# Earlier loading and splitting of the first expert weight and the output biases, and a one-pass quartic reciprocal square root

A Trainium2 kernel in raw Bass, reviewed for correctness before it was run.

## The reference

~~~python
import numpy as np
import jax
import jax.numpy as jnp
def _softmax(x, axis=-1):
    return jax.nn.softmax(x, axis=axis)
def _gelu(x):
    return jax.nn.gelu(x, approximate=True)
def _silu(x):
    return jax.nn.silu(x)
def _sigmoid(x):
    return jax.nn.sigmoid(x)
def _layernorm(x, axis=-1, eps=1e-05):
    m = jnp.mean(x, axis=axis, keepdims=True)
    v = jnp.var(x, axis=axis, keepdims=True)
    return (x - m) / jnp.sqrt(v + eps)
def _scatter_add(tgt, idx, src, axis=0):
    return tgt.at[idx].add(src)
def _segment_sum(src, seg, n):
    return jax.ops.segment_sum(src, seg, n)
kernel_name = 'mk_seq_postln_d1_jaxref_r8_83b021'
def setup_inputs(seed: int=0):
    np.random.seed(seed)
    _w = jnp.asarray
    def _L0_attn_setup():
        import jax, jax.numpy as jnp
        import numpy as np
        B, S, D = (4, 256, 128)
        def _xavier(key, shape):
            bound = float(np.sqrt(6.0 / (shape[0] + shape[1])))
            return jax.random.uniform(key, shape, dtype=jnp.float32, minval=-bound, maxval=bound)
        key = jax.random.key(seed)
        k0, k1, k2, k3 = jax.random.split(key, 4)
        return {'embeddings': jax.random.normal(k0, (B, S, D), dtype=jnp.float32), 'W_Q': _xavier(k1, (D, D)), 'W_K': _xavier(k2, (D, D)), 'W_V': _xavier(k3, (D, D))}
    _L0_attn_in = _L0_attn_setup()
    def _L0_ffn_setup():
        import jax, jax.numpy as jnp
        import numpy as np
        TOP_K = 2
        TEMP = 0.9
        EPS = 1e-05
        B, S, D, F, E = (2, 256, 128, 512, 8)
        def _moe_forward(x, gate_w, gate_b, w1, b1, w2, b2, ln_g, ln_b):
            logits = (x @ gate_w + gate_b) / TEMP
            topk_vals, topk_idx = jax.lax.top_k(logits, TOP_K)
            keep = jax.nn.one_hot(topk_idx, E, dtype=jnp.bool_).any(-2)
            masked = jnp.where(keep, logits, -jnp.inf)
            gate_probs = jax.nn.softmax(masked, axis=-1)
            h = jnp.einsum('bsd,edf->bsef', x, w1) + b1
            h = jax.nn.gelu(h, approximate=False)
            expert_out = jnp.einsum('bsef,efd->bsed', h, w2) + b2
            out = jnp.einsum('bse,bsed->bsd', gate_probs, expert_out)
            mu = out.mean(-1, keepdims=True)
            var = out.var(-1, keepdims=True)
            out = (out - mu) / jnp.sqrt(var + EPS) * ln_g + ln_b
            return out
        key = jax.random.key(seed)
        ks = jax.random.split(key, 4)
        scale_in = 1.0 / np.sqrt(D)
        scale_ff = 1.0 / np.sqrt(F)
        return {'x': jax.random.normal(ks[0], (B, S, D), jnp.float32), 'gate_w': jax.random.normal(ks[1], (D, E), jnp.float32) * scale_in, 'gate_b': jnp.zeros((E,), jnp.float32), 'w1': jax.random.normal(ks[2], (E, D, F), jnp.float32) * scale_in, 'b1': jnp.zeros((E, F), jnp.float32), 'w2': jax.random.normal(ks[3], (E, F, D), jnp.float32) * scale_ff, 'b2': jnp.zeros((E, D), jnp.float32), 'ln_g': jnp.ones((D,), jnp.float32), 'ln_b': jnp.zeros((D,), jnp.float32)}
    _L0_ffn_in = _L0_ffn_setup()
    _d = {'L0_attn_embeddings': _L0_attn_in['embeddings'], 'L0_attn_W_Q': _L0_attn_in['W_Q'], 'L0_attn_W_K': _L0_attn_in['W_K'], 'L0_attn_W_V': _L0_attn_in['W_V'], 'L0_ffn_gate_w': _L0_ffn_in['gate_w'], 'L0_ffn_gate_b': _L0_ffn_in['gate_b'], 'L0_ffn_w1': _L0_ffn_in['w1'], 'L0_ffn_b1': _L0_ffn_in['b1'], 'L0_ffn_w2': _L0_ffn_in['w2'], 'L0_ffn_b2': _L0_ffn_in['b2'], 'L0_ffn_ln_g': _L0_ffn_in['ln_g'], 'L0_ffn_ln_b': _L0_ffn_in['ln_b']}
    _x0 = _d['L0_attn_embeddings']
    _d['L0_attn_embeddings'] = jax.random.normal(jax.random.fold_in(jax.random.key(seed), 1), (8, 512, 128), dtype=_x0.dtype)
    del _x0
    return _d
def reference(L0_attn_embeddings, L0_attn_W_Q, L0_attn_W_K, L0_attn_W_V, L0_ffn_gate_w, L0_ffn_gate_b, L0_ffn_w1, L0_ffn_b1, L0_ffn_w2, L0_ffn_b2, L0_ffn_ln_g, L0_ffn_ln_b):
    def _L0_attn_ref(embeddings, W_Q, W_K, W_V):
        import jax, jax.numpy as jnp
        import numpy as np
        B, S, D = (4, 256, 128)
        def _xavier(key, shape):
            bound = float(np.sqrt(6.0 / (shape[0] + shape[1])))
            return jax.random.uniform(key, shape, dtype=jnp.float32, minval=-bound, maxval=bound)
        _, seq_len, d = embeddings.shape
        Q = embeddings @ W_Q
        K = embeddings @ W_K
        V = embeddings @ W_V
        scale = 1.0 / jnp.sqrt(jnp.float32(d))
        scores = jnp.einsum('bqd,bkd->bqk', Q, K) * scale
        causal = jnp.tril(jnp.ones((seq_len, seq_len), dtype=bool))
        scores = jnp.where(causal[None, :, :], scores, -jnp.inf)
        probs = jax.nn.softmax(scores, axis=-1)
        return jnp.einsum('bqk,bkd->bqd', probs, V)
    def _L0_ffn_ref(x, gate_w, gate_b, w1, b1, w2, b2, ln_g, ln_b):
        import jax, jax.numpy as jnp
        import numpy as np
        TOP_K = 2
        TEMP = 0.9
        EPS = 1e-05
        B, S, D, F, E = (2, 256, 128, 512, 8)
        def _moe_forward(x, gate_w, gate_b, w1, b1, w2, b2, ln_g, ln_b):
            logits = (x @ gate_w + gate_b) / TEMP
            topk_vals, topk_idx = jax.lax.top_k(logits, TOP_K)
            keep = jax.nn.one_hot(topk_idx, E, dtype=jnp.bool_).any(-2)
            masked = jnp.where(keep, logits, -jnp.inf)
            gate_probs = jax.nn.softmax(masked, axis=-1)
            h = jnp.einsum('bsd,edf->bsef', x, w1) + b1
            h = jax.nn.gelu(h, approximate=False)
            expert_out = jnp.einsum('bsef,efd->bsed', h, w2) + b2
            out = jnp.einsum('bse,bsed->bsd', gate_probs, expert_out)
            mu = out.mean(-1, keepdims=True)
            var = out.var(-1, keepdims=True)
            out = (out - mu) / jnp.sqrt(var + EPS) * ln_g + ln_b
            return out
        return _moe_forward(x, gate_w, gate_b, w1, b1, w2, b2, ln_g, ln_b)
    x = L0_attn_embeddings
    x = _layernorm(x + _L0_attn_ref(x, L0_attn_W_Q, L0_attn_W_K, L0_attn_W_V), axis=-1)
    x = _layernorm(x + _L0_ffn_ref(x, L0_ffn_gate_w, L0_ffn_gate_b, L0_ffn_w1, L0_ffn_b1, L0_ffn_w2, L0_ffn_b2, L0_ffn_ln_g, L0_ffn_ln_b), axis=-1)
    return x
_drawn_inputs = setup_inputs
def setup_inputs(seed=0):
    import zlib
    import numpy as np
    out = dict(_drawn_inputs(seed))
    spreads = {'L0_ffn_gate_b': (0.0, 0.1),
     'L0_ffn_b1': (0.0, 0.1),
     'L0_ffn_b2': (0.0, 0.1),
     'L0_ffn_ln_g': (1.0, 0.2),
     'L0_ffn_ln_b': (0.0, 0.1)}
    factors = {}
    for name, (base, spread) in spreads.items():
        noise = np.random.default_rng([zlib.crc32(name.encode()), seed]).standard_normal(out[name].shape)
        drawn = base * np.exp(spread * noise) if base else spread * noise
        out[name] = jnp.asarray(drawn.astype(out[name].dtype))
    for name, factor in factors.items():
        out[name] = (out[name] * factor).astype(out[name].dtype)
    return out
~~~

## The kernel before

This version passed the check below.

Parts that the change does not touch are left out, as marked.

~~~python
from contextlib import ExitStack
import concourse.bass as bass
from concourse import mybir
F32 = mybir.dt.float32
F16 = mybir.dt.float16
BF16 = mybir.dt.bfloat16
I32 = mybir.dt.int32
U32 = mybir.dt.uint32
U8 = mybir.dt.uint8
ALU = mybir.AluOpType
ACT = mybir.ActivationFunctionType
AX = mybir.AxisListType
P = 128
GROUPS = (5, 3)
UNROLL = 12
LAG = 3
AHEAD = 3
PAUSE = 200
TEMPERATURE = 0.9
EPS = 1e-5
BSCALE = 64.0
MASKED = -1e30
RSQRT_MAGIC = float(0x5F3759DF)
def moe_block(nc, emb, W_Q, W_K, W_V, gate_w, gate_b, w1, b1, w2, b2, ln_g, ln_b, out):
    B, S, D = emb.shape
    E, _, F = w1.shape
    TB = S // P
    NT = B * TB
    N = NT * P
    FC = F // P
    TOPK = 2
    SCALE = float(D) ** -0.5
    G = len(GROUPS)
    assert D == P and TB == 4 and sum(GROUPS) == B and E == 8 and G == 2
    group_b0 = [sum(GROUPS[:g]) for g in range(G)]
    group_tiles = [nb * TB * TOPK + E - 1 for nb in GROUPS]
    group_first = [sum(group_tiles[:g]) for g in range(G)]
    region = [nb * S + P for nb in GROUPS]
    region_0 = [sum(region[h] * E + (E - 1) * P for h in range(g)) for g in range(G)]
    SLOTS = sum(region[g] * E + (E - 1) * P for g in range(G))
    J = sum(group_tiles)
    MOST_TILES = max(group_tiles)
    BODIES = -(-J // UNROLL)
    LAST = J - (BODIES - 1) * UNROLL
    BOUND = group_first[1] // UNROLL
    BLOCKS = 2 * E - 1
    ROW = D + 2
    GATE, BACK = D, D + 1
    slots = nc.dram_tensor("slots", [SLOTS, ROW], F32, kind="Internal").ap()
    returned = nc.dram_tensor("returned", [TOPK * N + G * BLOCKS * P, D], F32, kind="Internal").ap()
    ctx = ExitStack()
    with ctx:
        def sb(name, shape, dt=F32):
            return ctx.enter_context(nc.sbuf_tensor(name, shape, dt))
        def sem(name):
            return ctx.enter_context(nc.semaphore(name))
# ... lines 57 to 68 left out
        tile_row = sb("tile_row", [1, G, MOST_TILES])
        x = sb("x", [P, NT, D])
        wq, wk, wv = (sb(n, [P, D]) for n in ("wq", "wk", "wv"))
        wqkT = sb("wqkT", [P, 2 * D])
        mqk = sb("mqk", [P, D])
        xT = sb("xT", [P, S])
        gT = sb("gT", [P, S])
        v = sb("v", [P, TB, D])
        OFF = [P * i * (i + 1) // 2 for i in range(TB + 1)]
        probs = sb("probs", [P, OFF[TB]])
        probsT = sb("probsT", [P, OFF[TB]])
        negmax = sb("negmax", [P, NT])
        rowsum = sb("rowsum", [P, NT])
        rinv = sb("rinv", [P, TB])
        z = sb("z", [P, TB, D])
        stats = sb("stats", [P, TB, 6])
        moments = sb("moments", [P, TB, 2])
        rstd, shift = sb("rstd", [P, TB]), sb("shift", [P, TB])
        var, square = sb("var", [P, TB]), sb("square", [P, TB])
        xnT = sb("xnT", [P, S])
        rows = sb("rows", [P, TOPK, NT, ROW])
        gw = sb("gw", [P, E])
        gb = sb("gb", [P, E])
        lng = sb("lng", [P, D])
        lnb = sb("lnb", [P, D])
        logits = sb("logits", [P, TB, E])
        top = sb("top", [P, TB, E])
        topi = sb("topi", [P, TB, E], U32)
        gap = sb("gap", [P, NT])
        egap = sb("egap", [P, NT])
        chosen = sb("chosen", [P, 2, TOPK, TB, E], F16)
        both = sb("both", [P, 2, TB + 1, E], F16)
        running = sb("running", [P, 2, E])
# ... lines 102 to 119 left out
        BLOCK = B1 + 4 * FC
        experts = sb("experts", [P, E, BLOCK], U8)
        LO = 32
# ... lines 123 to 126 left out
        XT_RING, H_RING, Y_RING = 4, 6, 16
        slot_x = sb("slot_x", [P, UNROLL, ROW])
        slot_back = sb("slot_back", [P, J], U32)
        slot_xT = sb("slot_xT", [P, XT_RING, 2 * P], F16)
        h = sb("h", [P, H_RING, F])
        y = sb("y", [P, Y_RING, D])
        SETS = []
        for g, nb in enumerate(GROUPS):
            t0, m = group_b0[g] * TB, nb * TB // 2
            SETS += [(t0, t0 + m, g), (t0 + m, t0 + 2 * m, g)]
        pair = sb("pair", [P, TOPK, NT, D])
        w1_loaded_to = pair[:, 0, :, :].rearrange("p (e c) d -> p e (c d)", e=E)
        sum_stats = sb("sum_stats", [P, NT, 6])
        sum_moments = sb("sum_moments", [P, NT, 2])
        sum_var, sum_tmp = sb("sum_var", [P, NT]), sb("sum_tmp", [P, NT])
        sum_rstd, sum_shift = sb("sum_rstd", [P, NT]), sb("sum_shift", [P, NT])
        bank = [ctx.enter_context(nc.psum_tensor(f"bank{i}", [P, 512], F32)) for i in range(8)]
        A0, A1, S01, S2, S3, T0, T1, O = bank
        score = [S01[:, 0:P], S01[:, P:3 * P], S2[:, 0:3 * P], S3[:, 0:4 * P]]
        psT, psH, psY = (A0, O), (S01, S2, S3), (T0, T1, A1)
        prefix_psum = A1[:, P:P + (TB + 1) * E]
        const_ready = sem("const_ready")
        ones_ready = sem("ones_ready")
        w_loaded = sem("w_loaded")
        gate_loaded, b1_loaded = sem("gate_loaded"), sem("b1_loaded")
        small_loaded = sem("small_loaded")
        x_loaded = [sem(f"x_loaded{b}") for b in range(B)]
        w1_loaded, ew_loaded = [sem(f"w1_loaded{k}") for k in range(E)], sem("ew_loaded")
        w1_hi_ready, w1_split = sem("w1_hi_ready"), sem("w1_split")
        wT_psum, wT_ready = sem("wT_psum"), sem("wT_ready")
# ... lines 157 to 189 left out
        NCONST, FIRST_CONST = 15 + len(SETS), 4
        UNITS = 3
        UNIT = [(0, 1), (2,), (3,)]
# ... lines 193 to 201 left out
        def returns_of(g):
            end = group_first[g] + group_tiles[g]
            return [16 * len(range(s, end, Y_RING)) for s in range(Y_RING)]
        LOAD_AT = group_first[1] + 18
        FINAL_AT = group_first[1] + 12
        UNITS_A_TILE = 2
        EARLY_TILES, LATE_TILES = (SETS[n][1] - SETS[n][0] for n in (0, 2))
        LATE_ACT = LATE_TILES // 4 * 2
        NORM_AT = ((0, 0, FINAL_AT + 7), (1, 0, FINAL_AT + 13), (0, 1, FINAL_AT + 19))
        @block.sync
        def _(sp):
            emb_t = emb.rearrange("b (t p) d -> b p t d", p=P)
            def load_x(b):
                sp.dma_start(x[:, b * TB:(b + 1) * TB, :], emb_t[b]).then_inc(x_loaded[b], 16)
            def copy_rows(b):
                tiles = slice(b * TB, (b + 1) * TB)
                sp.wait_ge(xn_split, b + 1)
                sp.dma_start(rows[:, 1, tiles, 0:D], rows[:, 0, tiles, 0:D]).then_inc(rows_copied[b], 16)
            def fill_pads(g, e, at):
                sp.dma_start(slots[bass.ds(at, P), :], empty[:, g * BLOCKS + e, :]).then_inc(padded_out[g], 16)
            def pad_rows(g):
                _, at = nc.values_load_multi_w_load_instructions(
                    pad_at[0:1, g, :], engines=[mybir.EngineType.SP], min_val=0, max_val=SLOTS - P,
                    skip_runtime_bounds_check_because="a region has room for a tile behind its last row")
                return at
            def tile_rows(first, n):
                _, at = nc.values_load_multi_w_load_instructions(
                    row_of[0:1, bass.ds(first, n)], engines=[mybir.EngineType.SP], min_val=0, max_val=SLOTS - P,
                    skip_runtime_bounds_check_because="table_link() computes a tile's first row")
                return at
            def load_slots(s, at):
                sp.dma_start(slot_x[:, s, :], slots[bass.ds(at, P), :]).then_inc(slot_loaded[s], 16)
            def load_pair(n):
                t0, t1, _ = SETS[n]
                for k in range(TOPK):
                    sp.dma_start(pair[:, k, t0:t1, :],
                                 returned[k * N + t0 * P:k * N + t1 * P, :].rearrange("(p t) d -> p t d", p=P)).then_inc(pair_loaded[n], 16)
            load_x(0)
            sp.dma_start(wq[:], W_Q).then_inc(w_loaded, 16)
            sp.dma_start(wk[:], W_K).then_inc(w_loaded, 16)
            sp.dma_start(wv[:], W_V).then_inc(w_loaded, 16)
            load_x(1)
            sp.dma_start(b1_rows[:], b1.rearrange("e (c p) -> (e c) p", p=P)).then_inc(b1_loaded, 16)
            sp.dma_start(gw[:], gate_w).then_inc(gate_loaded, 16)
            sp.dma_start(gb[:], gate_b.rearrange("(a e) -> a e", a=1).broadcast_to([P, E])).then_inc(gate_loaded, 16)
            load_x(2)
            for r in (0, LO):
                sp.dma_start(bias_f[r:r + E, :], b2).then_inc(bias_loaded, 16)
            for b in range(3, B):
                load_x(b)
            for row, src in ((lng, ln_g), (lnb, ln_b)):
                sp.dma_start(row[:], src.rearrange("(a e) -> a e", a=1).broadcast_to([P, D])).then_inc(small_loaded, 16)
            for e in range(E):
                sp.dma_start(w1_loaded_to[:, e, :], w1[e]).then_inc(w1_loaded[e], 16)
            for e in range(E):
                sp.dma_start(experts[:, e, W2:HOT].bitcast(F32).rearrange("p (c d) -> p c d", c=FC),
                             w2[e].rearrange("(c p) d -> p c d", p=P)).then_inc(ew_loaded, 16)
            sp.wait_ge(const_ready, NCONST)
            for g in range(G):
                first = region_0[g] + region[g] * E
                sp.dma_start(slots[first:first + (E - 1) * P, :].rearrange("(j p) w -> p j w", p=P),
                             empty[:, g * BLOCKS + E:(g + 1) * BLOCKS, :]).then_inc(emptied, 16)
            for b in range(group_b0[1]):
                copy_rows(b)
            copy_rows(group_b0[1])
            sp.wait_ge(numbers_ready, 1)
            for e, at in enumerate(pad_rows(0)):
                fill_pads(0, e, at)
# ... lines 270 to 278 left out
            def body(i, pads=()):
                tiles = LAST if isinstance(i, int) and i == BODIES - 1 else UNROLL
                at = tile_rows(i * UNROLL, tiles)
                for s in range(tiles):
# ... lines 283 to 291 left out
                    if isinstance(i, int):
                        for n, (t0, t1, g) in enumerate(SETS):
                            if g == 0 and j == LOAD_AT + 2 * n:
                                if n == 0:
# ... lines 296 to 304 left out
            for r, done in enumerate(returns_of(1)):
                sp.wait_ge(y_returned[r], done)
            for n, (t0, t1, g) in enumerate(SETS):
                if g == 1:
                    load_pair(n)
            out_p = out.rearrange("b (t p) d -> p (b t) d", p=P)
            for n, (t0, t1, _) in enumerate(SETS):
                sp.wait_ge(res_ready[n], (t1 - t0) // 2)
                sp.dma_start(out_p[:, t0:t1, :], pair[:, 1, t0:t1, :]).then_inc(stored, 16)
            sp.wait_ge(stored, 16 * len(SETS))
        @block.tensor
        def _(pe):
# ... lines 317 to 340 left out
            def transpose_probs(b, u):
                bk = (T0, T1, T0)[u]
                pe.wait_ge(probs_ready, b * UNITS + (u + 1))
                if u == 2:
                    pe.wait_ge(pT_ready, b * UNITS + 1)
                elif u == 0 and b:
                    pe.wait_ge(pT_ready, b * UNITS)
                o0 = OFF[UNIT[u][0]]
# ... lines 349 to 366 left out
            def transpose_xn(b):
                pe.wait_ge(xn_ready, b + 1)
                if b:
                    pe.wait_ge(logits_read, b)
                    pe.wait_ge(route_read, b)
                else:
                    pe.wait_ge(b1_ready, 1)
                for t in range(TB):
# ... lines 375 to 383 left out
            def prefix_sums(b):
# ... lines 385 to 391 left out
                m.then_inc(route_psum, 1)
            def step(b):
                if b < B - 1:
                    transpose_x(b + 1)
# ... lines 396 to 426 left out
            for b in range(B):
                step(b)
            pe.wait_ge(ew_loaded, 16 * E)
            pe.wait_ge(w1_split, E)
# ... lines 431 to 457 left out
            def contract(j, s, at):
                pe.wait_ge(h_ready, j + 1)
                if not isinstance(j, int) or j > 2:
                    pe.wait_ge(y_ready, j - 2)
                elif j == 2:
                    pe.wait_ge(route_read, B)
                o = psY[s % 3][:, 0:D]
# ... lines 465 to 474 left out
            def body(i, first=False, last=False):
                tiles = LAST if last else UNROLL
                at = expert_blocks(i * UNROLL, tiles + LAG)
                for s in range(tiles):
# ... lines 479 to 504 left out
        def _(act):
# ... lines 506 to 518 left out
            def normalise_x(b):
                act.wait_ge(rstd_ready, b + 1)
                for t in range(TB):
                    m = nc.scalar.activation(xn(b * TB + t), z[:, t, :], ACT.Identity, bias=shift[:, t:t + 1], scale=rstd[:, t:t + 1])
                m.then_inc(xn_ready, 1)
            def take_xn_hi(b):
                act.wait_ge(xn_ready, b + 1)
                nc.scalar.activation(xn_half(b, 0), x[:, b * TB:(b + 1) * TB, :], ACT.Copy).then_inc(xn_hi_ready, 1)
            def take_w1_hi(k):
                act.wait_ge(w1_loaded[k], 16)
                nc.scalar.activation(part(W1_HI, W1_LO, F16)[:, k, :], w1_loaded_to[:, k, :], ACT.Copy, scale=BSCALE).then_inc(w1_hi_ready, 1)
            def exponentials(b):
                for u in range(UNITS):
# ... lines 532 to 542 left out
                act.wait_ge(gap_ready, b + 1)
                nc.scalar.activation(egap[:, tiles], gap[:, tiles], ACT.Tanh, scale=0.5 / TEMPERATURE).then_inc(egap_ready, 1)
            def step(b):
                if b < B - 1:
                    copy_xT(b + 1)
                copy_probsT(b, 0)
                copy_probsT(b, 1)
                if b < B - 1:
                    copy_g(b + 1)
                if b > 1:
                    gate_tanh(b - 2)
                copy_probsT(b, 2)
                if b:
                    normalise_x(b - 1)
                if b < B - 1:
                    copy_v(b + 1)
                if b:
                    take_xn_hi(b - 1)
                    copy_xnT(b - 1)
                take_w1_hi(b)
                if b < B - 1:
                    exponentials(b + 1)
            act.wait_ge(ones_ready, 1)
            nc.scalar.activation(egap[:, 0:1], ones[:, 0:1], ACT.Exp)
            act.wait_ge(wT_psum, 1)
            nc.scalar.activation(wqkT[:], A1[:, 0:2 * P], ACT.Copy).then_inc(wT_ready, 1)
            act.wait_ge(m_psum, 1)
            nc.scalar.activation(mqk[:], A1[:, 2 * P:3 * P], ACT.Copy, scale=SCALE).then_inc(m_ready, 1)
            copy_xT(0)
            copy_g(0)
            copy_v(0)
            exponentials(0)
            for b in range(B):
                step(b)
            def expert_blocks(first, n):
                _, e = nc.values_load_multi_w_load_instructions(expert_of[0:1, bass.ds(first, n)],
                                                                engines=[mybir.EngineType.Activation], min_val=0, max_val=(E - 1) * BLOCK,
                                                                skip_runtime_bounds_check_because="table_link() computes 0 .. E - 1 blocks")
                return e
            def gelu(j, s, at):
                act.wait_ge(h_psum, j + 1)
                for c in range(FC):
                    cols = slice(c * P, (c + 1) * P)
                    m = nc.scalar.activation(h[:, s % H_RING, cols], psH[s % 3][:, cols], ACT.Gelu,
                                             bias=part_of(at, B1 + 4 * c, B1 + 4 * (c + 1), F32), scale=1.0 / BSCALE)
                m.then_inc(h_ready, 1)
            def normalise(n, second, first, end):
                t0 = SETS[n][0]
                act.wait_ge(moments_ready[n], second + 1)
                for t in range(t0 + first, t0 + end, 2):
                    for k in (t, t + 1):
                        m = nc.scalar.activation(pair[:, 1, k, :], pair[:, 0, k, :], ACT.Identity,
                                                 bias=sum_shift[:, k:k + 1], scale=sum_rstd[:, k:k + 1])
                    m.then_inc(res_ready[n] if second else normed[n], 1)
            def body(i, first=False, last=False):
                tiles = LAST if last else UNROLL
                blocks = expert_blocks(LAG + i * UNROLL, tiles)
                for s in range(tiles):
# ... lines 601 to 631 left out
        def _(dve):
# ... lines 633 to 635 left out
                    dve.wait_ge(scores_psum, b * UNITS + (u + 1))
                    for i in UNIT[u]:
                        m = vec.reduce_max(negmax[:, b * TB + i:b * TB + i + 1], score[i], AX.X, negate=True)
                    m.then_inc(negmax_ready, 1)
            def residual(b):
                dve.wait_ge(attn_psum, b + 1)
                vec.reciprocal(rinv[:], rowsum[:, b * TB:(b + 1) * TB])
                dve.drain()
                if b:
                    dve.wait_ge(xn_ready, b)
                for t in range(TB):
                    m = vec.scalar_tensor_tensor(out=z[:, t, :], in0=O[:, t * P:(t + 1) * P], scalar=rinv[:, t:t + 1],
                                                 in1=x[:, b * TB + t, :], op0=ALU.mult, op1=ALU.add)
                m.then_inc(attn_read, 1)
            def rsqrt_step(i, r, variance, tmp):
                if i == 0:
                    vec.tensor_scalar(r.bitcast(I32), variance.bitcast(I32), -0.5, RSQRT_MAGIC, ALU.mult, ALU.add)
                elif i in (1, 5):
                    vec.tensor_tensor(tmp, r, r, ALU.mult)
                elif i == 2:
                    vec.tensor_tensor(tmp, tmp, variance, ALU.mult)
                elif i == 3:
                    vec.scalar_tensor_tensor(out=tmp, in0=tmp, scalar=-10.0 / 3.0, in1=tmp, op0=ALU.add, op1=ALU.mult)
                elif i == 4:
                    vec.scalar_tensor_tensor(out=r, in0=tmp, scalar=5.0, in1=r, op0=ALU.add, op1=ALU.mult)
                elif i == 6:
                    vec.scalar_tensor_tensor(out=tmp, in0=tmp, scalar=-0.5 * 0.375 ** 3, in1=variance, op0=ALU.mult, op1=ALU.mult)
                else:
                    vec.scalar_tensor_tensor(out=r, in0=tmp, scalar=1.5 * 0.375, in1=r, op0=ALU.add, op1=ALU.mult)
            def take_xn_lo(b):
                dve.wait_ge(xn_hi_ready, b + 1)
                vec.tensor_tensor(xn_half(b, 1), x[:, b * TB:(b + 1) * TB, :], xn_half(b, 0), ALU.subtract).then_inc(xn_split, 1)
            def take_w1_lo(k):
                dve.wait_ge(w1_hi_ready, k + 1)
                vec.scalar_tensor_tensor(out=part(W1_LO, W2, F16)[:, k, :], in0=w1_loaded_to[:, k, :], scalar=BSCALE,
                                         in1=part(W1_HI, W1_LO, F16)[:, k, :], op0=ALU.mult, op1=ALU.subtract).then_inc(w1_split, 1)
            def add_ln_b(b):
                x1 = x[:, b * TB:(b + 1) * TB, :]
                vec.tensor_tensor(x1, x1, lnb[:].rearrange("p (a d) -> p a d", a=1).broadcast_to([P, TB, D]), ALU.add)
            def norm_and_choose(b, norm=True, choose=True):
                c = b - 1
                ctiles, buf = slice(c * TB, (c + 1) * TB), c % 2
                if choose:
# ... lines 679 to 683 left out
                if choose:
                    dve.wait_ge(logits_psum, b)
                    vec.tensor_tensor(logits[:], A1[:, 0:TB * E].rearrange("p (t e) -> p t e", t=TB),
                                      gb[:].rearrange("p (a e) -> p a e", a=1).broadcast_to([P, TB, E]), ALU.add).then_inc(logits_read, 1)
                dve.drain()
                if norm:
                    for t in range(TB):
                        vec.bn_aggr(moments[:, t, :], stats[:, t, :])
                if choose:
                    for t in range(TB):
                        vec.max(top[:, t, :], logits[:, t, :])
                dve.drain()
                if norm:
                    vec.tensor_scalar(var[:].rearrange("p (t a) -> p t a", a=1), moments[:, :, 1:2], EPS, None, ALU.add)
                if choose:
                    for t in range(TB):
                        vec.max_index(topi[:, t, :], top[:, t, :], logits[:, t, :])
                    vec.tensor_tensor(gap[:, ctiles].rearrange("p (t a) -> p t a", a=1), top[:, :, 1:2], top[:, :, 0:1],
                                      ALU.subtract).then_inc(gap_ready, 1)
                dve.drain()
                if norm:
                    rsqrt_step(0, rstd[:], var[:], square[:])
                if choose:
                    for k in range(TOPK):
                        vec.tensor_tensor(chosen[:, buf, k, :, :],
                                          expert_id[:].rearrange("p (a e) -> p a e", a=1).broadcast_to([P, TB, E]),
                                          topi[:, :, k:k + 1].broadcast_to([P, TB, E]), ALU.is_equal)
                if norm:
                    dve.drain()
                    rsqrt_step(1, rstd[:], var[:], square[:])
                if choose:
                    if not norm:
                        dve.drain()
                    vec.tensor_tensor(both[:, buf, 0:TB, :], chosen[:, buf, 0, :, :], chosen[:, buf, 1, :, :], ALU.add).then_inc(both_ready, 1)
                if norm:
                    for i in range(2, 8):
                        dve.drain()
                        rsqrt_step(i, rstd[:], var[:], square[:])
                    dve.drain()
                    vec.scalar_tensor_tensor(out=shift[:].rearrange("p (t a) -> p t a", a=1), in0=moments[:, :, 0:1], scalar=-1.0,
                                             in1=rstd[:].rearrange("p (t a) -> p t a", a=1), op0=ALU.mult, op1=ALU.mult).then_inc(rstd_ready, 1)
            ROUTE_LINKS = 4
            def route_link(b, q):
                g = 0 if b < group_b0[1] else 1
                tiles, buf = slice(b * TB, (b + 1) * TB), b % 2
                so_far = first_place[:, g, :] if b == group_b0[g] else running[:, buf, :]
                if q == 0:
                    dve.wait_ge(route_psum, b + 1)
                    vec.tensor_tensor(place[:].rearrange("p (t e) -> p t e", e=E),
                                      prefix_psum[:, 0:TB * E].rearrange("p (t e) -> p t e", e=E),
                                      so_far.rearrange("p (a e) -> p a e", a=1).broadcast_to([P, TB, E]), ALU.add)
                    vec.tensor_tensor(running[:, 1 - buf, :], prefix_psum[:, TB * E:], so_far, ALU.add).then_inc(route_read, 1)
                elif q == 1:
                    vec.tensor_tensor(picked_place[:], place[:].rearrange("p (a m) -> p a m", a=1).broadcast_to([P, TOPK, TB * E]),
                                      chosen[:, buf, :, :, :].rearrange("p k t e -> p k (t e)"), ALU.mult)
                elif q == 2:
                    vec.tensor_reduce(slot_f[:], picked_place[:].rearrange("p k (t e) -> p (k t) e", e=E), AX.X, ALU.add)
                    dve.wait_ge(egap_ready, b + 1)
                    vec.tensor_scalar(rows[:, 0, tiles, GATE], egap[:, tiles], -0.5, 0.5, ALU.mult, ALU.add)
                else:
                    vec.tensor_copy(slot_of[:, b, :], slot_f[:])
                    vec.tensor_scalar(rows[:, 1, tiles, GATE], egap[:, tiles], 0.5, 0.5, ALU.mult, ALU.add).then_inc(dispatch_ready, 1)
            TABLE_LINKS = 8
            def table_link(g, q):
# ... lines 748 to 750 left out
                if q == 0:
                    vec.tensor_tensor(count[:], done, first_place[0:1, g, :], ALU.subtract)
                    vec.tensor_copy(pad_at[:, g, :], done)
                elif q == 1:
                    vec.tensor_scalar(padded_i[:], count[:], float(P - 1), None, ALU.add)
                elif q == 2:
                    vec.tensor_scalar(padded_i[:], padded_i[:], -P, None, ALU.bitwise_and)
                elif q == 3:
                    vec.tensor_copy(padded[:], padded_i[:])
                elif q == 4:
                    vec.tensor_tensor_scan(ends[:], ones[0:1, :], padded[:], 0.0, ALU.mult, ALU.add)
                    vec.tensor_scalar(skip[:], padded[:], -1.0, float(region[g]), ALU.mult, ALU.add)
                elif q == 5:
                    vec.tensor_tensor(passed[:, 0:nt, :],
                                      tile_start[:, 0:nt].rearrange("p (t a) -> p t a", a=1).broadcast_to([1, nt, E]),
                                      ends[:].rearrange(by_tile, a=1).broadcast_to([1, nt, E]), ALU.is_ge)
                elif q == 6:
                    vec.tensor_reduce(passed_n[:, 0:nt], passed[:, 0:nt, :], AX.X, ALU.add)
                    vec.tensor_tensor(skipped[:, 0:nt, :], passed[:, 0:nt, :],
                                      skip[:].rearrange(by_tile, a=1).broadcast_to([1, nt, E]), ALU.mult)
                else:
                    vec.tensor_scalar(expert_of[:, LAG + j0:LAG + j0 + nt], passed_n[:, 0:nt], float(E - 1), float(BLOCK), ALU.min, ALU.mult)
                    vec.tensor_reduce(skipped_n[:, 0:nt], skipped[:, 0:nt, :], AX.X, ALU.add)
                    dve.drain()
                    vec.tensor_tensor(row_of[:, j0:j0 + nt], skipped_n[:, 0:nt], tile_row[:, g, 0:nt], ALU.add).then_inc(numbers_ready, 1)
            def step(b):
                if b > 1:
                    for q in range(ROUTE_LINKS):
                        route_link(b - 2, q)
                        dve.drain()
                    if b - 2 == group_b0[1] - 1:
                        for q in range(TABLE_LINKS):
                            table_link(0, q)
                            dve.drain()
                residual(b)
                if b < B - 1:
                    maxima(b + 1)
                norm_and_choose(b, choose=b > 0)
                take_w1_lo(b)
            def split_biases():
                dve.wait_ge(bias_loaded, 32)
                low = slice(LO, LO + E)
                vec.tensor_scalar(bias_f[low, :], bias_f[low, :], BSCALE, None, ALU.mult).then_inc(bias_ready, 1)
                vec.tensor_scalar(bias[0:E, :], bias_f[0:E, :], BSCALE, None, ALU.mult).then_inc(bias_ready, 1)
                dve.wait_ge(bias_ready, 2)
                vec.tensor_copy(bias_t[low, :], bias_f[low, :]).then_inc(bias_ready, 1)
                dve.wait_ge(bias_ready, 3)
                vec.tensor_tensor(bias[low, :], bias_f[low, :], bias_t[low, :], ALU.subtract).then_inc(bias_ready, 2)
            vec.memset(both[:], 0.0)
            vec.memset(ones[:], 1.0).then_inc(ones_ready, 1)
            dve.wait_ge(ones_ready, 1)
            maxima(0)
            dve.wait_ge(b1_psum, 1)
            vec.tensor_copy(part(B1, BLOCK, F32), A1[:, 0:E * FC].rearrange("p (e c) -> p e c", e=E)).then_inc(b1_ready, 1)
            step(0)
            dve.wait_ge(gate_loaded, 32)
            dve.wait_ge(const_ready, NCONST)
            step(1)
            split_biases()
            for b in range(2, B):
                step(b)
            def copy_slots(j):
                dve.wait_ge(slotT_psum, j + 1)
                vec.tensor_copy(slot_back[:, j:j + 1], slot_x[:, j % UNROLL, BACK:ROW])
                vec.tensor_copy(slot_xT[:, j % XT_RING, :], psT[j % 2][:].bitcast(F16)[:, 0:2 * P]).then_inc(slotT_ready, 1)
            def weigh(j):
                dve.wait_ge(y_psum, j + 1)
                if j >= Y_RING:
                    dve.wait_ge(y_returned[j % Y_RING], 16 * (j // Y_RING))
                vec.tensor_scalar(y[:, j % Y_RING, :], psY[j % 3][:, 0:D], slot_x[:, j % UNROLL, GATE:BACK], None, ALU.mult).then_inc(y_ready, 1)
            def set_stats(n, first, end):
                t0 = SETS[n][0]
                for t in range(t0 + first, t0 + end):
                    vec.bn_stats(sum_stats[:, t, :], pair[:, 0, t, :])
            def set_moments(n):
                t0, t1, _ = SETS[n]
                for t in range(t0, t1):
                    vec.bn_aggr(sum_moments[:, t, :], sum_stats[:, t, :])
            def set_rstd(n, third):
                t0, t1, _ = SETS[n]
                rstd_, var_, tmp_ = sum_rstd[:, t0:t1], sum_var[:, t0:t1], sum_tmp[:, t0:t1]
                one = "p (t a) -> p t a"
                if third == 0:
                    vec.tensor_scalar(var_.rearrange(one, a=1), sum_moments[:, t0:t1, 1:2], EPS, None, ALU.add)
                    dve.drain()
                for q in ((0, 1), (2, 3, 4), (5, 6, 7))[third]:
                    rsqrt_step(q, rstd_, var_, tmp_)
                    dve.drain()
                if third == 2:
                    vec.scalar_tensor_tensor(out=sum_shift[:, t0:t1].rearrange(one, a=1), in0=sum_moments[:, t0:t1, 0:1],
                                             scalar=-1.0, in1=sum_rstd[:, t0:t1].rearrange(one, a=1),
                                             op0=ALU.mult, op1=ALU.mult).then_inc(moments_ready[n], 1)
            def times_ln_g(n, first, end):
                t0 = SETS[n][0]
                z_ = pair[:, 1, t0 + first:t0 + end, :]
                vec.tensor_tensor(z_, z_, lng[:].rearrange("p (a d) -> p a d", a=1).broadcast_to([P, end - first, D]), ALU.mult)
            def plus_residual(n, first, end):
                t0 = SETS[n][0]
                tiles = slice(t0 + first, t0 + end)
                vec.tensor_tensor(pair[:, 0, tiles, :], pair[:, 1, tiles, :], x[:, tiles, :], ALU.add)
            ADD, HEAD, REST = 2, 9, 13
            EARLY_UNITS = 2 * (ADD + HEAD + REST)
            def add_pair(n, first, end):
                tiles = slice(SETS[n][0] + first, SETS[n][0] + end)
                vec.tensor_tensor(pair[:, 0, tiles, :], pair[:, 0, tiles, :], pair[:, 1, tiles, :], ALU.add)
            def early_unit(u):
                half = EARLY_TILES // 2
                dve.drain()
                second = u >= 2 * (ADD + HEAD)
                n, q = divmod(u - 2 * (ADD + HEAD), REST) if second else divmod(u, ADD + HEAD)
                if not second and q < ADD:
                    if q == 0:
                        dve.wait_ge(pair_loaded[n], 16 * TOPK)
                    add_pair(n, q * half, (q + 1) * half)
                elif second and q < 4:
                    first, end = ((0, half), (half, EARLY_TILES))[q % 2]
                    if q < 2:
                        dve.wait_ge(normed[n], -(-end // 2))
                        times_ln_g(n, first, end)
                    else:
                        plus_residual(n, first, end)
                else:
                    q -= 4 if second else ADD
                    if q < 5:
                        set_stats(n, EARLY_TILES * q // 5, EARLY_TILES * (q + 1) // 5)
                    elif q == 5:
                        set_moments(n)
                    else:
                        set_rstd(n, q - 6)
            def moments_of(n):
# ... lines 881 to 883 left out
                dve.drain()
                for third in range(3):
                    set_rstd(n, third)
            def gain_and_residual(n):
                dve.wait_ge(normed[n], LATE_TILES // 2)
# ... lines 889 to 892 left out
            def late_sets():
                dve.drain()
                dve.wait_ge(pair_loaded[2], 16 * TOPK)
                t0, t1, _ = SETS[2]
                vec.tensor_tensor(pair[:, 0, t0:t1, :], pair[:, 0, t0:t1, :], pair[:, 1, t0:t1, :], ALU.add)
                dve.drain()
                moments_of(2)
# ... lines 900 to 905 left out
                dve.drain()
                t0, t1, _ = SETS[3]
                for t in range(t0 + LATE_ACT, t1):
                    m = vec.tensor_scalar(pair[:, 1, t, :], pair[:, 0, t, :], sum_rstd[:, t:t + 1], sum_shift[:, t:t + 1],
                                          ALU.mult, ALU.add)
                m.then_inc(res_ready[3], (LATE_TILES - LATE_ACT) // 2)
            LN_B_AT = 24
# ... lines 913 to 944 left out
        def _(pool):
# ... lines 946 to 965 left out
            for k in range(G):
                g_.iota(first_place[:, k, :], [[region[k], E]], base=region_0[k], **small).then_inc(const_ready if k else made, 1)
            for k in range(G):
                g_.iota(tile_row[:, k, :], [[P, MOST_TILES]], base=region_0[k], **small).then_inc(const_ready if k else made, 1)
            for t0, t1, _ in SETS:
                g_.iota(rows[:, :, t0:t1, BACK], [[N, TOPK], [1, t1 - t0]], base=t0 * P, channel_multiplier=t1 - t0,
                        allow_small_or_imprecise_dtypes=True).then_inc(const_ready, 1)
            g_.memset(expert_of[:], 0).then_inc(const_ready, 1)
# ... lines 974 to 985 left out
            RETURNS_AHEAD = 3
# ... lines 987 to 989 left out
            def dispatch(b, t):
                for k in range(TOPK):
                    pause((b * TB + t) * TOPK + k + 1 + (RETURNS_AHEAD if b == B - 1 else 0))
                    c = k * TB + t
                    g_.indirect_dma_start(slots, bass.IndirectOffsetOnAxis(ap=slot_of[:, b, c:c + 1], axis=0),
                                          rows[:, k, b * TB + t, :], None).then_inc(dispatched[0 if b < group_b0[1] else 1], 16)
            def give_back(j):
                if j < J - 4:
                    pause(NT * TOPK + j + 1 if j >= RETURNS_AHEAD else NT * TOPK - TB * TOPK + j + 1)
                pool.wait_ge(y_ready, j + 1)
                g_.indirect_dma_start(returned, bass.IndirectOffsetOnAxis(ap=slot_back[:, j:j + 1], axis=0),
                                      y[:, j % Y_RING, :], None).then_inc(y_returned[j % Y_RING], 16)
            def add_pair(n):
                t0, t1, _ = SETS[n]
                pool.wait_ge(pair_loaded[n], 16 * TOPK)
                g_.tensor_tensor(pair[:, 0, t0:t1, :], pair[:, 0, t0:t1, :], pair[:, 1, t0:t1, :], ALU.add).then_inc(added[n], 1)
            for b in range(B):
                if b == B - 1:
# ... lines 1008 to 1016 left out
_INS = ["L0_attn_embeddings", "L0_attn_W_Q", "L0_attn_W_K", "L0_attn_W_V", "L0_ffn_gate_w", "L0_ffn_gate_b",
        "L0_ffn_w1", "L0_ffn_b1", "L0_ffn_w2", "L0_ffn_b2", "L0_ffn_ln_g", "L0_ffn_ln_b"]
def kernel(**inputs):
# ... lines 1020 to 1025 left out
    for name in _INS:
        a = _np.ascontiguousarray(inputs[name])
        arrays[f"in_{name}_dram"] = a
        args.append(nc.dram_tensor(f"in_{name}_dram", a.shape, _mybir.dt.from_np(a.dtype), kind="ExternalInput").ap())
    shape = arrays["in_L0_attn_embeddings_dram"].shape
    args.append(nc.dram_tensor("out_0_dram", shape, _mybir.dt.float32, kind="ExternalOutput").ap())
# ... lines 1032 to 1035 left out
~~~

## The change

The change moves the expert `w1` loads near the front of the sync queue. It spreads their high/low fp16 split over the idle time of ScalarE and VectorE around the first attention batch, instead of doing one expert per batch step. The split of `b2` also moves to the front of the VectorE program, so the later steps carry only attention, norm and routing work. The reciprocal square root keeps its bit-trick seed but replaces two correction rounds with one factored quartic, which shortens the chain of dependent, drained VectorE instructions.

~~~diff
--- before.py
+++ after.py
@@ -20,8 +20,9 @@
 EPS = 1e-5
 BSCALE = 64.0
 MASKED = -1e30
 RSQRT_MAGIC = float(0x5F3759DF)
+QUARTIC = (0.7233632580081846, -3.0692217589170276, 2.7563912133421797, -0.6537088515563995, 0.8934708139898944)
 def moe_block(nc, emb, W_Q, W_K, W_V, gate_w, gate_b, w1, b1, w2, b2, ln_g, ln_b, out):
     B, S, D = emb.shape
     E, _, F = w1.shape
     TB = S // P
@@ -83,9 +84,9 @@
         z = sb("z", [P, TB, D])
         stats = sb("stats", [P, TB, 6])
         moments = sb("moments", [P, TB, 2])
         rstd, shift = sb("rstd", [P, TB]), sb("shift", [P, TB])
-        var, square = sb("var", [P, TB]), sb("square", [P, TB])
+        var, square, square2 = sb("var", [P, TB]), sb("square", [P, TB]), sb("square2", [P, TB])
         xnT = sb("xnT", [P, S])
         rows = sb("rows", [P, TOPK, NT, ROW])
         gw = sb("gw", [P, E])
         gb = sb("gb", [P, E])
@@ -137,9 +138,9 @@
         pair = sb("pair", [P, TOPK, NT, D])
         w1_loaded_to = pair[:, 0, :, :].rearrange("p (e c) d -> p e (c d)", e=E)
         sum_stats = sb("sum_stats", [P, NT, 6])
         sum_moments = sb("sum_moments", [P, NT, 2])
-        sum_var, sum_tmp = sb("sum_var", [P, NT]), sb("sum_tmp", [P, NT])
+        sum_var, sum_tmp, sum_tmp2 = (sb(n, [P, NT]) for n in ("sum_var", "sum_tmp", "sum_tmp2"))
         sum_rstd, sum_shift = sb("sum_rstd", [P, NT]), sb("sum_shift", [P, NT])
         bank = [ctx.enter_context(nc.psum_tensor(f"bank{i}", [P, 512], F32)) for i in range(8)]
         A0, A1, S01, S2, S3, T0, T1, O = bank
         score = [S01[:, 0:P], S01[:, P:3 * P], S2[:, 0:3 * P], S3[:, 0:4 * P]]
@@ -212,8 +213,10 @@
         def _(sp):
             emb_t = emb.rearrange("b (t p) d -> b p t d", p=P)
             def load_x(b):
                 sp.dma_start(x[:, b * TB:(b + 1) * TB, :], emb_t[b]).then_inc(x_loaded[b], 16)
+            def load_w1(k):
+                sp.dma_start(w1_loaded_to[:, k, :], w1[k]).then_inc(w1_loaded[k], 16)
             def copy_rows(b):
                 tiles = slice(b * TB, (b + 1) * TB)
                 sp.wait_ge(xn_split, b + 1)
                 sp.dma_start(rows[:, 1, tiles, 0:D], rows[:, 0, tiles, 0:D]).then_inc(rows_copied[b], 16)
@@ -239,21 +242,25 @@
             load_x(0)
             sp.dma_start(wq[:], W_Q).then_inc(w_loaded, 16)
             sp.dma_start(wk[:], W_K).then_inc(w_loaded, 16)
             sp.dma_start(wv[:], W_V).then_inc(w_loaded, 16)
+            for k in range(3):
+                load_w1(k)
             load_x(1)
+            for k in range(3, 5):
+                load_w1(k)
             sp.dma_start(b1_rows[:], b1.rearrange("e (c p) -> (e c) p", p=P)).then_inc(b1_loaded, 16)
             sp.dma_start(gw[:], gate_w).then_inc(gate_loaded, 16)
             sp.dma_start(gb[:], gate_b.rearrange("(a e) -> a e", a=1).broadcast_to([P, E])).then_inc(gate_loaded, 16)
-            load_x(2)
             for r in (0, LO):
                 sp.dma_start(bias_f[r:r + E, :], b2).then_inc(bias_loaded, 16)
+            for k in range(5, E):
+                load_w1(k)
+            load_x(2)
             for b in range(3, B):
                 load_x(b)
             for row, src in ((lng, ln_g), (lnb, ln_b)):
                 sp.dma_start(row[:], src.rearrange("(a e) -> a e", a=1).broadcast_to([P, D])).then_inc(small_loaded, 16)
-            for e in range(E):
-                sp.dma_start(w1_loaded_to[:, e, :], w1[e]).then_inc(w1_loaded[e], 16)
             for e in range(E):
                 sp.dma_start(experts[:, e, W2:HOT].bitcast(F32).rearrange("p (c d) -> p c d", c=FC),
                              w2[e].rearrange("(c p) d -> p c d", p=P)).then_inc(ew_loaded, 16)
             sp.wait_ge(const_ready, NCONST)
@@ -553,14 +560,16 @@
                     gate_tanh(b - 2)
                 copy_probsT(b, 2)
                 if b:
                     normalise_x(b - 1)
+                else:
+                    for k in range(5, E):
+                        take_w1_hi(k)
                 if b < B - 1:
                     copy_v(b + 1)
                 if b:
                     take_xn_hi(b - 1)
                     copy_xnT(b - 1)
-                take_w1_hi(b)
                 if b < B - 1:
                     exponentials(b + 1)
             act.wait_ge(ones_ready, 1)
             nc.scalar.activation(egap[:, 0:1], ones[:, 0:1], ACT.Exp)
@@ -569,9 +578,13 @@
             act.wait_ge(m_psum, 1)
             nc.scalar.activation(mqk[:], A1[:, 2 * P:3 * P], ACT.Copy, scale=SCALE).then_inc(m_ready, 1)
             copy_xT(0)
             copy_g(0)
+            for k in range(3):
+                take_w1_hi(k)
             copy_v(0)
+            for k in range(3, 5):
+                take_w1_hi(k)
             exponentials(0)
             for b in range(B):
                 step(b)
             def expert_blocks(first, n):
@@ -646,23 +659,22 @@
                 for t in range(TB):
                     m = vec.scalar_tensor_tensor(out=z[:, t, :], in0=O[:, t * P:(t + 1) * P], scalar=rinv[:, t:t + 1],
                                                  in1=x[:, b * TB + t, :], op0=ALU.mult, op1=ALU.add)
                 m.then_inc(attn_read, 1)
-            def rsqrt_step(i, r, variance, tmp):
+            def rsqrt_step(i, r, variance, tmp, tmp2):
                 if i == 0:
                     vec.tensor_scalar(r.bitcast(I32), variance.bitcast(I32), -0.5, RSQRT_MAGIC, ALU.mult, ALU.add)
-                elif i in (1, 5):
+                elif i == 1:
                     vec.tensor_tensor(tmp, r, r, ALU.mult)
                 elif i == 2:
-                    vec.tensor_tensor(tmp, tmp, variance, ALU.mult)
+                    vec.scalar_tensor_tensor(out=tmp, in0=tmp, scalar=QUARTIC[0], in1=variance, op0=ALU.mult, op1=ALU.mult)
                 elif i == 3:
-                    vec.scalar_tensor_tensor(out=tmp, in0=tmp, scalar=-10.0 / 3.0, in1=tmp, op0=ALU.add, op1=ALU.mult)
+                    vec.scalar_tensor_tensor(out=tmp2, in0=tmp, scalar=QUARTIC[3], in1=tmp, op0=ALU.add, op1=ALU.mult)
+                    vec.scalar_tensor_tensor(out=tmp, in0=tmp, scalar=QUARTIC[1], in1=tmp, op0=ALU.add, op1=ALU.mult)
                 elif i == 4:
-                    vec.scalar_tensor_tensor(out=r, in0=tmp, scalar=5.0, in1=r, op0=ALU.add, op1=ALU.mult)
-                elif i == 6:
-                    vec.scalar_tensor_tensor(out=tmp, in0=tmp, scalar=-0.5 * 0.375 ** 3, in1=variance, op0=ALU.mult, op1=ALU.mult)
+                    vec.scalar_tensor_tensor(out=r, in0=tmp, scalar=QUARTIC[2], in1=r, op0=ALU.add, op1=ALU.mult)
                 else:
-                    vec.scalar_tensor_tensor(out=r, in0=tmp, scalar=1.5 * 0.375, in1=r, op0=ALU.add, op1=ALU.mult)
+                    vec.scalar_tensor_tensor(out=r, in0=tmp2, scalar=QUARTIC[4], in1=r, op0=ALU.add, op1=ALU.mult)
             def take_xn_lo(b):
                 dve.wait_ge(xn_hi_ready, b + 1)
                 vec.tensor_tensor(xn_half(b, 1), x[:, b * TB:(b + 1) * TB, :], xn_half(b, 0), ALU.subtract).then_inc(xn_split, 1)
             def take_w1_lo(k):
@@ -701,25 +713,25 @@
                     vec.tensor_tensor(gap[:, ctiles].rearrange("p (t a) -> p t a", a=1), top[:, :, 1:2], top[:, :, 0:1],
                                       ALU.subtract).then_inc(gap_ready, 1)
                 dve.drain()
                 if norm:
-                    rsqrt_step(0, rstd[:], var[:], square[:])
+                    rsqrt_step(0, rstd[:], var[:], square[:], square2[:])
                 if choose:
                     for k in range(TOPK):
                         vec.tensor_tensor(chosen[:, buf, k, :, :],
                                           expert_id[:].rearrange("p (a e) -> p a e", a=1).broadcast_to([P, TB, E]),
                                           topi[:, :, k:k + 1].broadcast_to([P, TB, E]), ALU.is_equal)
                 if norm:
                     dve.drain()
-                    rsqrt_step(1, rstd[:], var[:], square[:])
+                    rsqrt_step(1, rstd[:], var[:], square[:], square2[:])
                 if choose:
                     if not norm:
                         dve.drain()
                     vec.tensor_tensor(both[:, buf, 0:TB, :], chosen[:, buf, 0, :, :], chosen[:, buf, 1, :, :], ALU.add).then_inc(both_ready, 1)
                 if norm:
-                    for i in range(2, 8):
+                    for i in range(2, 6):
                         dve.drain()
-                        rsqrt_step(i, rstd[:], var[:], square[:])
+                        rsqrt_step(i, rstd[:], var[:], square[:], square2[:])
                     dve.drain()
                     vec.scalar_tensor_tensor(out=shift[:].rearrange("p (t a) -> p t a", a=1), in0=moments[:, :, 0:1], scalar=-1.0,
                                              in1=rstd[:].rearrange("p (t a) -> p t a", a=1), op0=ALU.mult, op1=ALU.mult).then_inc(rstd_ready, 1)
             ROUTE_LINKS = 4
@@ -785,9 +797,11 @@
                 residual(b)
                 if b < B - 1:
                     maxima(b + 1)
                 norm_and_choose(b, choose=b > 0)
-                take_w1_lo(b)
+                if b == 0:
+                    for k in range(5, E):
+                        take_w1_lo(k)
             def split_biases():
                 dve.wait_ge(bias_loaded, 32)
                 low = slice(LO, LO + E)
                 vec.tensor_scalar(bias_f[low, :], bias_f[low, :], BSCALE, None, ALU.mult).then_inc(bias_ready, 1)
@@ -798,17 +812,20 @@
                 vec.tensor_tensor(bias[low, :], bias_f[low, :], bias_t[low, :], ALU.subtract).then_inc(bias_ready, 2)
             vec.memset(both[:], 0.0)
             vec.memset(ones[:], 1.0).then_inc(ones_ready, 1)
             dve.wait_ge(ones_ready, 1)
+            for k in range(3):
+                take_w1_lo(k)
             maxima(0)
+            for k in range(3, 5):
+                take_w1_lo(k)
+            split_biases()
             dve.wait_ge(b1_psum, 1)
             vec.tensor_copy(part(B1, BLOCK, F32), A1[:, 0:E * FC].rearrange("p (e c) -> p e c", e=E)).then_inc(b1_ready, 1)
             step(0)
             dve.wait_ge(gate_loaded, 32)
             dve.wait_ge(const_ready, NCONST)
-            step(1)
-            split_biases()
-            for b in range(2, B):
+            for b in range(1, B):
                 step(b)
             def copy_slots(j):
                 dve.wait_ge(slotT_psum, j + 1)
                 vec.tensor_copy(slot_back[:, j:j + 1], slot_x[:, j % UNROLL, BACK:ROW])
@@ -827,15 +844,15 @@
                 for t in range(t0, t1):
                     vec.bn_aggr(sum_moments[:, t, :], sum_stats[:, t, :])
             def set_rstd(n, third):
                 t0, t1, _ = SETS[n]
-                rstd_, var_, tmp_ = sum_rstd[:, t0:t1], sum_var[:, t0:t1], sum_tmp[:, t0:t1]
+                rstd_, var_, tmp_, tmp2_ = (a[:, t0:t1] for a in (sum_rstd, sum_var, sum_tmp, sum_tmp2))
                 one = "p (t a) -> p t a"
                 if third == 0:
                     vec.tensor_scalar(var_.rearrange(one, a=1), sum_moments[:, t0:t1, 1:2], EPS, None, ALU.add)
                     dve.drain()
-                for q in ((0, 1), (2, 3, 4), (5, 6, 7))[third]:
-                    rsqrt_step(q, rstd_, var_, tmp_)
+                for q in ((0, 1), (2, 3), (4, 5))[third]:
+                    rsqrt_step(q, rstd_, var_, tmp_, tmp2_)
                     dve.drain()
                 if third == 2:
                     vec.scalar_tensor_tensor(out=sum_shift[:, t0:t1].rearrange(one, a=1), in0=sum_moments[:, t0:t1, 0:1],
                                              scalar=-1.0, in1=sum_rstd[:, t0:t1].rearrange(one, a=1),
~~~

## The check

The check is the build for the chip, then a run in the instruction-level simulator with its race detector on. The run must end, and the outputs must be finite and agree with the reference within bounds. The ways it can end:

A. it passes
B. a data race: two accesses to the same memory (SBUF, PSUM or DRAM) that nothing orders, a PSUM bank conflict among them
C. a semaphore race: a wait that different increments can meet, or an increment or clear that is not ordered with a wait and can change what the wait sees
D. deadlock or hang: instructions wait on each other for ever, whether the build finds the cycle, the simulator stops, or the run times out
E. NaN or inf turns up in an output or on the way
F. wrong values: finite, but they differ from the reference by more than the check allows
G. a read of memory that was never written or still holds another tile's data, or an access out of bounds
H. the build refuses the kernel: no space, an operand or instruction that the hardware rules do not allow, or a check of the builder such as low-precision accumulation
I. the chip stops the program with an error

## The review, before the run

**Quartic numerics: safe.** With y = v·r², the steps form u = 0.72336·y and multiply r by (u²−3.06922u+2.75639)(u²−0.65371u+0.89347).
- At y = 1 the factors are 1.059483 and 0.943856, with product 1.0000000. The slope is −0.499998.
- At y = 0.9324, near the seed's 3.4 % error, the product is 1.0356162 against a true 1.0356163.
- This is fp32 accuracy.

**Quartic ordering: safe.** **Quartic ordering: likely safe.** Step 3 emits two instructions. Both read `tmp`, and the second overwrites it in place. That is write-after-read on one engine, with no drain between the two. `tmp2` is written in step 3 and read in step 5, with drains between. `range(2, 6)` and `((0, 1), (2, 3), (4, 5))` cover every step, and `HEAD` still counts three thirds.

**w1 counts: safe.**
- ScalarE runs k = 0–2, 3–4, 5–7, and VectorE uses the same order. `w1_hi_ready >= k + 1` therefore names the right producer.
- Each load has its own `w1_loaded[k]`.
- `w1_split` still reaches 8.
- The staging area `pair[:, 0]` is free this early.

**Deadlock: none found.**
- The moved DMAs wait on nothing.
- VectorE's first three waits need ScalarE past `copy_g(0)`, which needs only PE.
- For k = 5–7, ScalarE needs `copy_probsT(0, 2)`. VectorE has already issued `residual(0)` and `maxima(1)` by the time it waits.

**Space and names.** The new tiles add 16 + 128 bytes per partition, which is unlikely to matter.

**Ordering lost with the old `take_w1_lo(b)`.** Each VectorE step used to end by waiting for that step's ScalarE work. The explicit `xn_ready` wait in `residual` still protects `z`, `rstd` and `shift`. `egap_ready` and `xn_hi_ready` cover the rest.

PE's `pe.wait_ge(w1_split, E)` used to imply that VectorE had finished step 7, including its read of bank `O`. It now implies only step 0. `psT = (A0, O)` reuses `O`, so PE needs its own `attn_read` or `xn_ready` wait there. That code is not shown.

**Least trusted place: `split_biases()`.** It used to run after `dve.wait_ge(const_ready, NCONST)`. It now runs before that wait.
- It writes `bias[0:E, :]` and `bias[low, :]`, that is rows 0–7 and 32–39. Loading `b2` at rows 0 and `LO = 32` points to one matmul contracting over both groups of rows against the one-hot block.
- Rows 8–31 must then be initialised before the matmul reads them. No visible VectorE memset does this; it clears only `both` and `ones`. The likely writer is a Pool memset of the whole `bias` tile, counted in `const_ready`.
- Before the change, the full `NCONST = 19` wait ordered that memset ahead of VectorE's writes.
- Now VectorE has only `bias_loaded`, which comes from DMAs that wait on nothing, plus chains through `w1_hi_ready` and `scores_psum`. Those chains reach Pool only as far as whatever PE waited for early, probably `FIRST_CONST = 4`.
- Unless the memset is among those first constants, Pool's write and VectorE's write to the same rows have no order between them. The values would probably come out right in time order, but a happens-before detector reports it.
- The Trainium skill's architecture overview states that engines run independently and are ordered only by semaphores. Pool's usual head start therefore does not count as order.

The move would be safe if `bias` is cleared among the early constants, or if the bias matmul is two separate 8-row matmuls. The visible code shows neither.

Chances: A 41%, B 48%, C 2%, D 3%, E 1%, F 2%, G 2%, H 1%, I 0%.

Forecast: B

## The result

The version failed with a data race.

~~~text
RaceCondition: Single-core race (core 0)
WRITE(bias) without proper synchronization with prior op WRITE(bias) which is Pool instruction #26, but this WRITE is only synchronized with Pool instructions through #11.
Prior Instruction I-11474 :  PL Memset out=[dt.float16@bias_set:[[128, 128], [1, 128]]] mode=Const constant=0  update:S[const_ready]++1
Current Instruction I-10012 : DVE TensorScalarPtr out=[dt.float16@bias_set:[[128, 8], [1, 128]]] in=[dt.float32@bias_f_set:[[128, 8], [1, 128]], 64] op0=AluOpType.mult reverse0=False op1=AluOpType.bypass reverse1=False apply_transpose=False is_tensor_scalar_addr=False is_scalar_tensor_tensor=False is_tensor_tensor_scan=False negate_second_output=False  update:S[bias_ready]++1
~~~

## The repair

A later version passed the same check. Against the failing version:

~~~diff
--- before.py
+++ after.py
@@ -812,24 +812,24 @@
                 vec.tensor_tensor(bias[low, :], bias_f[low, :], bias_t[low, :], ALU.subtract).then_inc(bias_ready, 2)
             vec.memset(both[:], 0.0)
             vec.memset(ones[:], 1.0).then_inc(ones_ready, 1)
             dve.wait_ge(ones_ready, 1)
             for k in range(3):
                 take_w1_lo(k)
             maxima(0)
             for k in range(3, 5):
                 take_w1_lo(k)
+            dve.wait_ge(const_ready, NCONST)
             split_biases()
             dve.wait_ge(b1_psum, 1)
             vec.tensor_copy(part(B1, BLOCK, F32), A1[:, 0:E * FC].rearrange("p (e c) -> p e c", e=E)).then_inc(b1_ready, 1)
             step(0)
             dve.wait_ge(gate_loaded, 32)
-            dve.wait_ge(const_ready, NCONST)
             for b in range(1, B):
                 step(b)
             def copy_slots(j):
                 dve.wait_ge(slotT_psum, j + 1)
                 vec.tensor_copy(slot_back[:, j:j + 1], slot_x[:, j % UNROLL, BACK:ROW])
                 vec.tensor_copy(slot_xT[:, j % XT_RING, :], psT[j % 2][:].bitcast(F16)[:, 0:2 * P]).then_inc(slotT_ready, 1)
             def weigh(j):
                 dve.wait_ge(y_psum, j + 1)
                 if j >= Y_RING:
~~~

## Which parts matter

Each of these was run through the same check:

- only the part of the repair at lines 821 to 821 (from `split_biases()`) of the failing version: passed the check
- only the part of the repair at lines 826 to 826 (from `dve.wait_ge(const_ready, NCONST)`) of the failing version: failed with a data race, as before

## Why

The fault is the move of `split_biases()` on VectorE. In the earlier version it ran after `step(1)`, and so after `dve.wait_ge(const_ready, NCONST)`. In the failing version it runs after `take_w1_lo(4)`, while that wait still stands further down, after `step(0)`.

The tool's message names both parties. The prior write is a Pool Memset of the fp16 tile `bias`, over all 128 partitions and 128 columns, with constant 0 and `update:S[const_ready]++1`. The current write is VectorE's multiply by 64 from `bias_f` into 8 rows of `bias`. That is this line, the first of the two in `split_biases()` that write `bias`:

`vec.tensor_scalar(bias[0:E, :], bias_f[0:E, :], BSCALE, None, ALU.mult).then_inc(bias_ready, 1)`

Both write rows 0 to 7, so something must put the Memset first. The only wait ahead of the write inside the function is `dve.wait_ge(bias_loaded, 32)`. It orders VectorE behind the two `b2` loads on the sync queue, which say nothing about Pool. `ones_ready` is raised by VectorE's own memset and brings no order from Pool. Whatever order the earlier waits on `w1_hi_ready` and `scores_psum` bring reaches only as far as Pool instruction #11. The Memset is #26. `NCONST` is 15 + 4 = 19, so the old wait for every constant covered the Memset.

The later write, `bias[low, :]`, lies under the same Memset and was equally uncovered. The run reported only the first write.

The repair has two parts, and the runs of parts decide between them. Putting `dve.wait_ge(const_ready, NCONST)` directly before `split_biases()` passed on its own. VectorE then cannot start either `bias` write until all the increments the wait counts have arrived, and one of those is the Memset's own. This is a real order on the same bytes, so it cures the fault and does not merely silence the check.

Removing the later copy of the wait failed alone with a data race as before. Once the wait stands earlier on the same engine, the later copy is redundant, so its removal is tidying.

Everything else in the change stays in the version that passed: the early `w1` loads, the regrouped high and low splits and the quartic reciprocal square root. None of it broke this check.

The evidence leaves some points open. The chain that brought VectorE's knowledge of Pool to #11 runs through lines left out, and so does the Memset's place among the `const_ready` increments. The values the unordered version would have produced are not shown. How long VectorE now waits at the earlier place is not shown either. Two other cures seem possible: moving the Memset ahead of the instructions already waited for, or giving it a semaphore of its own for VectorE to wait on. Neither was run.

## On a chip

It could do harm: if Pool's Memset landed after VectorE's writes, it would zero the scaled `b2` rows, and the expert output bias would be lost with no error. This rests on the code and on the Trainium skill's page "Trainium Architecture — The Big Picture", which says that engines run in parallel and are ordered only through semaphores. Whether the timing on a chip would ever produce that order is not shown.

## The review in hindsight

The review was right. The deciding step was to compare the place of the moved call with the wait it used to follow: "It used to run after `dve.wait_ge(const_ready, NCONST)`. It now runs before that wait." From the rows at 0 and `LO = 32` it inferred a Pool memset of the whole tile, counted in `const_ready`. The message shows exactly that memset.

One condition it gave for safety does not hold up: "if the bias matmul is two separate 8-row matmuls". What matters is whether an earlier write to `bias` exists and is ordered, not how the matmul reads the tile. With the Memset still in the program, two separate matmuls would leave this race in place.

Its other open suspicion, bank `O` after the weaker `w1_split` wait, is closed for this check by the run that added only the one wait and passed.

## What to carry to other kernels

When a call moves earlier on one engine, list every wait it used to follow and now precedes, and for each buffer the call reads or writes find the accesses, clears among them, that those waits covered. A clear by another engine is a write like any other: the later writer needs a wait, direct or through a chain of waits, that cannot pass before that very clear has finished, and a wait for its input DMA does not supply it unless that DMA was itself held behind the clear. When the order is lost, check that a wait for it stands ahead of the first dependent access and that nothing it waits for depends on this engine going on; a copy of the same wait further down on the same engine then adds no order, as long as the semaphore is not lowered in between.
